# A change to a kernel

A Trainium2 kernel in Tile. Each change is traced through the code before it is run; then its result is given, and at the end why.

## The inputs

From the reference program:

~~~python
kernel_name = 'mk_gps_d1_gnn_r16_cd2c35'
~~~

The reference program's inputs, by name, type and shape:

~~~text
x: float32 [625, 1024]
src: int32 [20000]
dst: int32 [20000]
L0_gnn_W_self0: float32 [1024, 1024]
L0_gnn_W_neigh0: float32 [1024, 1024]
L0_gnn_b0: float32 [1024]
L0_gnn_W_self1: float32 [1024, 1024]
L0_gnn_W_neigh1: float32 [1024, 1024]
L0_gnn_b1: float32 [1024]
L0_mix_Wq: float32 [1024, 1024]
L0_mix_Wk: float32 [1024, 1024]
L0_mix_Wv: float32 [1024, 1024]
L0_mix_Wo: float32 [1024, 1024]
L0_mix_bo: float32 [1024]
L0_ffn_router_w: float32 [1024, 8]
L0_ffn_w1: float32 [8, 1024, 1024]
L0_ffn_w2: float32 [8, 1024, 1024]
L0_ffn_shared_gate_up: float32 [1024, 2048]
L0_ffn_shared_down: float32 [1024, 1024]
L0_ffn_shared_gate_w: float32 [1024, 1]
~~~

## The kernel

This version passes the check below. Parts that the changes do not touch are left out, as marked.

~~~python
from contextlib import ExitStack
import concourse.bass as bass
import concourse.tile as tile
from concourse import mybir
from concourse.bass import ds
from concourse._compat import with_exitstack
from concourse.masks import make_identity
F32 = mybir.dt.float32
F32R = mybir.dt.float32r
F16 = mybir.dt.float16
BF16 = mybir.dt.bfloat16
I32 = mybir.dt.int32
# ... lines 13 to 16 left out
N = 625
T = 128
NT = -(-N // T)
NP = N + 1
D = 1024
KT = D // 128
# ... lines 23 to 30 left out
BITS = 5
HW = 313
RING = 40
NE = 8
CAPS = (224, 224, 224, 160, 160, 160, 128, 128)
WIDE = 6
REG = sum(CAPS)
OVB = 8
ROWS = REG + OVB * 128
SPARE = NT * T - N
ALL = ROWS + -(-2 * SPARE // 32) * 32
TURNED = [(half, 2 * g + u) for g in range(2) for half in range(2) for u in range(2)]
RANKS = (0, 1, 2, 6, 3, 4, 5, 7)
WARM = 20
MORE = 3
PARTS = ((0, 314), (314, 312))
EPS = 1e-5
MAGIC = 1.5 * 2.0 ** 23
def rows(t):
    return slice(0, min(T, N - t * T))
def cols(t):
    return slice(t * T, min((t + 1) * T, N))
def pieces(t):
    n = min(T, N - t * T)
    m = n // 16 * 16
    return [(slice(t * T + a, t * T + b), slice(a, b)) for a, b in ((0, m), (m, n)) if b > a]
@with_exitstack
def gps_layer(ctx: ExitStack, tc: tile.TileContext, x, src, dst,
              ws0, wn0, b0, ws1, wn1, b1, wq, wk, wv, wo, bo,
              router_w, w1, w2, sgu, sdown, sgw, out):
    nc = tc.nc
    const = ctx.enter_context(tc.tile_pool(name="const", bufs=1))
    big = ctx.enter_context(tc.tile_pool(name="big", bufs=6))
    wts = ctx.enter_context(tc.tile_pool(name="wts", bufs=3))
    tmp = ctx.enter_context(tc.tile_pool(name="tmp", bufs=5))
    small = ctx.enter_context(tc.tile_pool(name="small", bufs=4))
    psum = ctx.enter_context(tc.tile_pool(name="psum", bufs=8, space=bass.MemoryType.PSUM))
    dram = ctx.enter_context(tc.tile_pool(name="dram", bufs=1, space=bass.MemoryType.DRAM))
    def slot_t(name, dt=F32R):
        t = big.tile([128, KT, XP], dt, name=name, tag="big")
        return t
    def slot_n(name, dt=F32):
        t = big.tile([128, NT, D], dt, name=name, tag="big")
        return t
    def bank(name="ps"):
        return psum.tile([128, 512], F32, name=name, tag="ps")
    def split(srcap, hi, lo, eng=None, order=lambda ins: ins):
        return (order(nc.scalar.copy(hi, srcap)), order((eng or nc.vector).tensor_sub(lo, srcap, hi.bitcast(F32))))
    class Stream:
        def __init__(self, ahead, pair=None):
            self.pair, self.one, self.ready = pair, None, []
            self.todo, self.loaded, self.ahead, self.raw = [], 0, ahead, {}
            self.used = 0
            self.stop, self.more = None, None
        def add(self, ap):
            self.todo.append(ap)
        def load(self, upto):
            while self.loaded < min(upto, len(self.todo), self.stop or upto):
                ap = self.todo[self.loaded]
                if callable(ap):
                    ap = self.todo[self.loaded] = ap()
                if self.one is not None:
                    r = self.one
                elif self.more is not None and self.loaded % 2:
                    r = self.more.tile([128, D], F32, name="wmore", tag="wmore", bufs=MORE)
                else:
                    r = wts.tile([128, D], F32, name="wraw", tag="wraw")
                v = r.rearrange("p (a b) -> p a b", b=ap.shape[2])
                dma = nc.sync.dma_start(v, ap)
                if self.loaded < 3:
                    tc.keep_in_program_order(dma)
                self.raw[self.loaded] = r
                self.loaded += 1
        def next(self, eng=None, **order):
            if self.ready:
                return self.ready.pop(0)
            i = self.used
            self.used += 1
            self.load(max(i + self.ahead, i + 1))
            ap = self.todo[i]
            r = self.raw.pop(i)
            if self.pair is not None:
                hi, lo = self.pair[:, i % 2, 0, :], self.pair[:, i % 2, 1, :]
            else:
                hi = wts.tile([128, D], F32R, name="whi", tag="whi")
                lo = wts.tile([128, D], F32R, name="wlo", tag="wlo")
            split(r, hi, lo, eng, **order)
            b = ap.shape[2]
            return (hi.rearrange("p (a b) -> p a b", b=b), lo.rearrange("p (a b) -> p a b", b=b))
    st = Stream(3)
    def cols_ap(w, o):
        return w.rearrange("(k p) n -> p k n", p=128)[:, :, o * 128:(o + 1) * 128]
    def rows_ap(w, half, u):
        return w.rearrange("(k p) n -> p k n", p=128)[:, 2 * u:2 * u + 2, half * 512:(half + 1) * 512]
    def row_aps(w):
        return [rows_ap(w, half, u) for half in range(2) for u in range(4)]
    def pair_aps(w):
        v = w.rearrange("(k p) n -> p k n", p=128)
        return [v[:, 4 * g:4 * g + 4, q * 256:(q + 1) * 256] for q in range(4) for g in range(2)]
    def add_ws(w, base=0):
        for o in range(KT):
            st.add(cols_ap(w, base + o))
    def add_ts(w):
        for ap in row_aps(w):
            st.add(ap)
    add_ws(wk)
# ... lines 137 to 144 stand in the diff
        st.add(cols_ap(sgu, o))
        st.add(cols_ap(sgu, KT + o))
    def turned_aps(w):
        return [rows_ap(w, half, u) for half, u in TURNED]
    turns, turn_v = None, {}
    def ranked(w, aps, r, i):
        if r not in turn_v:
            turn_v[r] = nc.sync.value_load(turns[0:1, r:r + 1], min_val=0, max_val=NE - 1)
        return aps(w[ds(turn_v[r], 1)].rearrange("e k n -> (e k) n"))[i]
    for r in RANKS:
        for w, aps in ((w1, pair_aps), (w2, row_aps)) if r < WIDE else ((w1, row_aps), (w2, turned_aps)):
            for i in range(8):
                st.add(lambda w=w, aps=aps, r=r, i=i: ranked(w, aps, r, i))
    st.stop = len(st.todo)
    add_ts(sdown)
    def ts_half(xh, xl, accs, first=True, last=True, step=None):
        for u in range(4):
            wh, wl = st.next()
            for t in range(NT):
                c, acc = cols(t), accs[t][rows(t), :]
                for k in range(2):
                    kt = 2 * u + k
                    f = first and kt == 0
                    s = last and kt == KT - 1
                    nc.tensor.matmul(acc, xh[:, kt, c], wh[:, k, :], start=f, stop=False)
                    nc.tensor.matmul(acc, xh[:, kt, c], wl[:, k, :], start=False, stop=False)
                    nc.tensor.matmul(acc, xl[:, kt, c], wh[:, k, :], start=False, stop=s)
            if step:
                step(u)
    def ws_tile(xh, xl, accs, parts, last=True, w=None, step=None):
        wh, wl = w or st.next()
        for kt in range(KT):
            for (c0, n), ps in zip(parts, accs):
                c = slice(c0, c0 + n)
                s = last and kt == KT - 1
                nc.tensor.matmul(ps[:, :n], wh[:, kt, :], xh[:, kt, c], start=kt == 0, stop=False)
                nc.tensor.matmul(ps[:, :n], wh[:, kt, :], xl[:, kt, c], start=False, stop=False)
                nc.tensor.matmul(ps[:, :n], wl[:, kt, :], xh[:, kt, c], start=False, stop=s)
            if step:
                step()
    at_ctx = ExitStack()
    atp = at_ctx.enter_context(tc.tile_pool(name="atp", bufs=1))
    edge_ctx = ExitStack()
    edgep = edge_ctx.enter_context(tc.tile_pool(name="edgep", bufs=1))
    warm = const.tile([1, 1], F32, name="warm")
    nc.vector.memset(warm, 1.0)
# ... lines 191 to 203 left out
    def stats(xt, mv, half=None, order=None):
        st6 = half if half is not None else small.tile([128, 2, 6], F32, name="bnst")
        for h in range(2):
            if half is None:
                order(nc.vector.bn_stats(st6[:mv.shape[0], h, :], xt[:, h * 512:(h + 1) * 512]))
        (order or (lambda ins: ins))(nc.vector.bn_aggr(mv, st6[:mv.shape[0]]))
    def inv_std(var, y, z, a, order=lambda ins: ins):
        order(nc.vector.tensor_scalar(a, var, EPS, None, op0=ALU.add))
# ... lines 212 to 215 left out
        order(nc.vector.tensor_scalar(z, z, -0.5, 1.5, op0=ALU.mult, op1=ALU.add))
        order(nc.vector.tensor_mul(y, y, z))
    def normalise(eng, yt, xt, mean, y, z):
        if eng is nc.vector:
            nc.vector.tensor_scalar(yt, xt, mean, y, op0=ALU.subtract, op1=ALU.mult)
        else:
            nc.vector.scalar_tensor_tensor(z, mean, -1.0, y, op0=ALU.mult, op1=ALU.mult)
# ... lines 223 to 225 left out
    def to_t(nat, t, hi, lo, order=None, both={}):
        for g in range(2):
            ps = bank("pst").rearrange("p (a b) -> p a b", b=128)
            for k in range(4):
                kt = 4 * g + k
                tr = nc.tensor.transpose(ps[:, k, rows(t)], nat[:, kt], ident[rows(t), rows(t)])
                if order:
                    order(tr)
            done = split(ps[:, :, rows(t)], hi[:, 4 * g:4 * g + 4, cols(t)], lo[:, 4 * g:4 * g + 4, cols(t)],
                         **both)
        return done
    def pad(*tiles):
        for t in tiles:
            nc.vector.memset(t[:, :, N:NP].bitcast(F32), 0.0)
    def recip(dsttile, a, scratch):
        nc.vector.reciprocal(dsttile, a)
        nc.vector.scalar_tensor_tensor(scratch, dsttile, -1.0, a, op0=ALU.mult, op1=ALU.mult)
        nc.vector.tensor_scalar(scratch, scratch, 2.0, None, op0=ALU.add)
        nc.vector.tensor_mul(dsttile, dsttile, scratch)
    xnh, xnl = slot_t("xnh"), slot_t("xnl")
    pad(xnh, xnl)
    ei = edgep.tile([EP, 2, 2 * ET], I32, name="ei")
    xts = big.tile([128, NT, D], F32, name="xts", tag="big")
    keep = tc.keep_in_program_order
    def load_x(t):
        for r, p in pieces(t):
# ... lines 252 to 256 left out
    for t in range(2, NT):
        st.load(t - 1)
# ... lines 259 to 307 left out
    def keys_step(s):
# ... lines 309 to 317 left out
        wh, wl = wks[o]
        c0, n = ((0, 2 * T), (2 * T, NP - 2 * T))[i] if o < 3 else PARTS[i]
        c, ps = slice(c0, c0 + n), kps[0]
        for kt in range(4 * h, 4 * h + 4):
# ... lines 322 to 333 left out
        for _ in range(n):
# ... lines 335 to 395 left out
        for _ in range(n):
# ... lines 397 to 401 left out
        for _ in range(n):
# ... lines 403 to 427 left out
    hself = slot_t("hself", F32)
# ... lines 429 to 433 left out
    degs = const.tile([128, 5, NT], F32, name="degs")
# ... lines 435 to 437 left out
    def unpack():
        for s in range(NT - 1, 0, -1):
            step = 2.0 ** (BITS * (s - 2))
# ... lines 441 to 451 left out
        ps = bank("psdg")
# ... lines 453 to 463 left out
        ps = bank("psdm").rearrange("p (a b) -> p a b", b=128)
# ... lines 465 to 473 left out
    def recount():
        acc = tmp.tile([128, NP], F32, name="acc", tag="tmp")
        sep = tmp.tile([128, 2, HW], F32, name="sep", tag="tmp")
        ct = tmp.tile([128, HW], F32, name="ct", tag="tmp")
        nc.vector.tensor_tensor(edst, edst, first_dst[:ET, None, :, None].to_broadcast([ET, 2, NG, CH // 2]), op=ALU.add)
        nc.vector.tensor_scalar(field[:ET], esrc, float(HW), None, op0=ALU.is_ge)
        nc.vector.scalar_tensor_tensor(esrc, field[:ET], -float(HW), esrc, op0=ALU.mult, op1=ALU.add)
        nc.vector.tensor_scalar(field[:ET], field[:ET], 4095.0, 1.0, op0=ALU.mult, op1=ALU.add)
        with tc.For_i(0, NT, 1) as r:
            nc.vector.memset(acc, 0.0)
            with tc.For_i(0, NG, 1) as g:
                ps = bank("pa")
                for i in range(CH):
                    h = tmp.tile([128, WIN + HW + 1], F16, name="hrare", tag="tmp")
                    nc.vector.tensor_scalar(h[:ET, :WIN], iota[:ET, :WIN], edst[:, i // 8, ds(g, 1), i % 8], None, op0=ALU.is_equal)
                    nc.vector.tensor_scalar(h[:ET, WIN:WIN + HW], iota[:ET, :HW], esrc[:, i // 8, ds(g, 1), i % 8],
                                            field[:ET, i // 8, ds(g, 1), i % 8], op0=ALU.is_equal, op1=ALU.mult)
                    nc.tensor.matmul(ps[:, :HW], h[:ET, :WIN], h[:ET, WIN:WIN + HW], start=i == 0, stop=i == CH - 1)
                nc.scalar.activation(ct, ps[:, :HW], AF.Identity, bias=mid, scale=2.0 ** -12)
                nc.vector.tensor_scalar(sep[:, 1, :], ct, MAGIC, None, op0=ALU.subtract)
                nc.vector.scalar_tensor_tensor(sep[:, 0, :], sep[:, 1, :], -4096.0, ps[:, :HW],
                                               op0=ALU.mult, op1=ALU.add)
                nc.vector.tensor_add(acc, acc, sep.rearrange("p a s -> p (a s)"))
            nc.gpsimd.dma_start(ard[ds(r * WIN, WIN), :], acc)
            nc.vector.tensor_scalar(edst, edst, float(WIN), None, op0=ALU.subtract)
        for j in range(NT):
            aj = tmp.tile([128, NP], F32, name="aj", tag="tmp")
            nc.gpsimd.dma_start(aj[rows(j)], ard[cols(j), :])
            for s in range(NT):
                ps = bank("psat")
                nc.tensor.transpose(ps[rows(s), rows(j)], aj[rows(j), cols(s)], ident[rows(j), rows(j)])
                al = tmp.tile([128, T], F32R, name="al", tag="tmp")
                split(ps[rows(s), rows(j)], ath[rows(s), s, cols(j)], al[rows(s), rows(j)])
                nc.gpsimd.dma_start(atd[cols(s), cols(j)], al[rows(s), rows(j)])
        for t in range(NT):
            pt = bank("psdt")
            for s in range(NT):
                al = tmp.tile([128, T], F32R, name="al", tag="tmp")
                nc.gpsimd.dma_start(al[rows(s), rows(t)], atd[cols(s), cols(t)])
                nc.tensor.matmul(pt[rows(t), :2], ath[rows(s), s, cols(t)], two[rows(s)], start=s == 0, stop=False)
                nc.tensor.matmul(pt[rows(t), :2], al[rows(s), rows(t)], two[rows(s)], start=False, stop=s == NT - 1)
            nc.vector.tensor_copy(degs[rows(t), 0, t:t + 1], pt[rows(t), 0:1])
        inverse_degrees()
    def low_part(s):
        al = tmp.tile([128, NP], F32R, name="al", tag="tmp")
        nc.gpsimd.dma_start(al[rows(s), :N], atd[cols(s), :N])
        nc.vector.memset(al[rows(s), N:NP].bitcast(F32), 0.0)
        return al
    def inverse(t0, n):
        ps = bank("psd").rearrange("p (a b) -> p a b", b=128)
        for t in range(n):
            p = rows(t0 + t)
            nc.tensor.transpose(ps[:, t, p], degs[p, 2, t0 + t:t0 + t + 1].to_broadcast([p.stop, 128]), ident[p, p])
        c = slice(t0 * T, min((t0 + n) * T, N))
        nc.scalar.copy(dinv[:, c], ps.rearrange("p a b -> p (a b)")[:, :c.stop - c.start])
    xsd = dram.tile([ALL, D], F32, name="xsd")
    ysd = dram.tile([ALL, D], F32, name="ysd")
    zt = const.tile([128, 256], F32, name="zt")
    zrows = [(xsd, r) for r in range(0, ROWS, 256)] + [(ysd, r) for r in range(REG, ROWS, 256)]
    zrows = [(buf, r, min(256, ROWS - r)) for buf, r in zrows]
    def fill():
        for i, (buf, r, n) in enumerate(zrows):
            if i:
                nc.gpsimd.memset(zt, 0.0)
            else:
                nc.gpsimd.tensor_scalar(zt, hself[:, 7, :256], 0.0, 0.0, op0=ALU.max, op1=ALU.min)
            nc.gpsimd.dma_start(buf[r:r + n, :].rearrange("(p a) (c d) -> p (a c) d", p=128, d=256),
                                zt[:, None, :].to_broadcast([128, n // 32, 256]))
        nc.gpsimd.dma_start(ysd[ROWS:, :].rearrange("p (c d) -> p c d", d=256),
                            zt[:ALL - ROWS, None, :].to_broadcast([ALL - ROWS, 4, 256]))
    fill()
    qt = slot_t("qt", F32)
    def queries_back(half, t, q):
# ... lines 547 to 550 left out
        nc.scalar.copy(qt[:, 4 * half:4 * half + 4, cols(t)], pt[:, :, p])
    def queries(half, accs):
        for t in range(NT):
            p = rows(t)
            ps = accs[t][p, :].rearrange("p (h d) -> p h d", d=64)
            q = tmp.tile([128, 8, 64], F32, name="q", tag="tmp")
            qm = small.tile([128, 3, 8], F32, name="qm")
            nc.vector.reduce_max(qm[p, 0, :], ps, axis=AX.X)
            nc.vector.tensor_tensor(q[p], ps, qm[p, 0, :, None].to_broadcast([p.stop, 8, 64]), op=ALU.subtract)
            nc.scalar.activation(q[p], q[p], AF.Exp)
            nc.vector.reduce_sum(qm[p, 0, :], q[p], axis=AX.X)
            recip(qm[p, 1, :], qm[p, 0, :], qm[p, 2, :])
            nc.vector.tensor_tensor(q[p], q[p], qm[p, 1, :, None].to_broadcast([p.stop, 8, 64]), op=ALU.mult)
            yield half, t, q
    unpack()
    accs = [bank("psq") for _ in range(NT)]
    ts_half(xnh, xnl, accs)
    back = iter(list(queries(0, accs)))
    def queries_step(u):
        for a in (next(back, None), next(back, None)):
# ... lines 571 to 576 left out
    accs = [bank("psq") for _ in range(NT)]
    ts_half(xnh, xnl, accs, step=queries_step)
    back = iter(list(queries(1, accs)))
    mid_ctx = ExitStack()
    midp = mid_ctx.enter_context(tc.tile_pool(name="midp", bufs=1))
    dinv = midp.tile([128, NP], F32, name="dinv")
    def values_step(half, u):
        if half == 0:
            for a in (next(back, None), next(back, None)):
                if a:
                    queries_back(*a)
        elif u > 1:
            inverse(*((0, NT - 1), (NT - 1, 1))[u - 2])
    vnat = None
    for half in range(2):
        accs = [bank("psv") for _ in range(NT)]
        ts_half(xnh, xnl, accs, step=lambda u: values_step(half, u))
        vnat = vnat or slot_n("vnat")
        for t in range(NT):
            (nc.scalar.copy if t % 2 else nc.vector.tensor_copy)(
                vnat[rows(t), t, half * 512:(half + 1) * 512], accs[t][rows(t), :])
    recip(krs, ksum, kscr)
    nc.vector.tensor_scalar(krs, krs, 0.125, None, op0=ALU.mult)
    cbd = midp.tile([128, KT, 128], F32, name="cbd")
    nc.gpsimd.memset(cbd, 0.0)
    for o in range(KT):
        ps = bank("psc")
        for t in range(NT):
            c = slice(o * 128, (o + 1) * 128)
            nc.tensor.matmul(ps[:, :128], knat[rows(t), t, c], vnat[rows(t), t, c], start=t == 0, stop=t == NT - 1)
# ... lines 607 to 617 stand in the diff
            n = min(n, N - c0)
            ps = bank("psa")
            nc.tensor.matmul(ps[:, :n], cbd[:, o, :], qt[:, o, c0:c0 + n], start=True, stop=True)
            split(ps[:, :n], aoh[:, o, c0:c0 + n], aol[:, o, c0:c0 + n])
    bsums = big.tile([128, 2, D], F32, name="bsums", tag="big")
    bsum = bsums[:, 0, :]
    nc.gpsimd.dma_start(bsum[:T], b1[None, :].to_broadcast([T, D]))
    nc.gpsimd.dma_start(bsums[:T, 1, :], bo[None, :].to_broadcast([T, D]))
    nc.gpsimd.tensor_add(bsum[:T], bsum[:T], bsums[:T, 1, :])
    accd = dram.tile([N, D], F32, name="accd")
# ... lines 628 to 634 stand in the diff
            for r, q in pieces(t):
                nc.gpsimd.dma_start(xr[q], x[r, hs])
            nc.gpsimd.tensor_add(xr[p], xr[p], bsum[p, hs])
# ... lines 638 to 664 stand in the diff
        nc.vector.scalar_tensor_tensor(htl[:, o, :N], hr[:, :N], 0.0, hth[:, o, :N].bitcast(F32),
                                       op0=ALU.max, op1=ALU.subtract)
    hrs = None
    for group in ((0, 1, 2), (3, 4, 5), (6, 7)):
        accs = {o: [bank("psag") for _ in PARTS] for o in group}
        def part(o, s, g, a, start=False, stop=False):
            for (c0, n), ps in zip(PARTS, accs[o]):
                nc.tensor.matmul(ps[:, :n], g[rows(s), s, o * 128:(o + 1) * 128], a[rows(s), s, c0:c0 + n],
                                 start=start, stop=stop)
        for o in group:
            part(o, 0, g0h, ath, start=True)
        for o in group:
            part(o, 0, g0l, ath)
            for s in range(1, NT):
                part(o, s, g0h, ath)
                part(o, s, g0l, ath, stop=s == NT - 1)
            hr = tmp.tile([128, NP], F32, name="hr", tag="tmp")
            for (c0, n), ps in zip(PARTS, accs[o]):
                c = slice(c0, min(c0 + n, N))
                nc.vector.tensor_mul(hr[:, c], ps[:, :min(n, N - c0)], dinv[:, c])
            nc.vector.tensor_add(hr[:, :N], hr[:, :N], hself[:, o, :N])
            nc.scalar.activation(hth[:, o, :N], hr[:, :N], AF.Relu)
            if o:
                hidden_low(o - 1, hrs)
            hrs = hr
    hidden_low(KT - 1, hrs)
# ... lines 691 to 716 stand in the diff
            to_t(by_k(xfn[rows(t), t, :]), t, xfh, xfl, tc.keep_in_program_order)
    def last_mean(group, before=(), after={}):
        accs = {t: [bank("psm") for _ in range(2)] for t in group}
        def mean(t, s, a, g, start=False, stop=False):
            for h in range(2):
                nc.tensor.matmul(accs[t][h][rows(t), :], a[rows(s), s, cols(t)], g[rows(s), s, h * 512:(h + 1) * 512],
                                 start=start, stop=stop)
        for t in group:
            mean(t, 0, ath, g1h, start=True)
        for t in group:
            mean(t, 0, ath, g1l)
            for s in range(1, NT):
                if (t, s) == (group[0], 2):
                    turn(before)
                mean(t, s, ath, g1h)
                mean(t, s, ath, g1l, stop=s == NT - 1)
            for h in range(2):
                p = rows(t)
                xh = x2[p, t, h * 512:(h + 1) * 512]
                nc.vector.scalar_tensor_tensor(xh, accs[t][h][p, :], degs[p, 2, t:t + 1], xh,
                                               op0=ALU.mult, op1=ALU.add)
                nc.vector.bn_stats(xst[p, t, h, :], xh)
            last_norm(t)
            turn(after.get(t, ()))
    xfh, xfl, xfn = slot_t("xfh"), slot_t("xfl"), slot_n("xfn")
    nc.gpsimd.memset(xfn[96:, NT - 1, :], 0.0)
    pad(xfh, xfl)
    def last_norm(t):
# ... lines 745 to 748 left out
        normalise(nc.scalar if t < NT - 1 else nc.vector, by_k(xfn[p, t, :]),
                  x2[p, t, :].rearrange("p (k c) -> p k c", k=KT), lnv[p, t, 0:1], y, z)
# ... lines 751 to 755 left out
    late = ctx.enter_context(tc.tile_pool(name="late", bufs=1))
    rwf = late.tile([128, KT, 10], F32, name="rwf")
    nc.gpsimd.memset(rwf, 0.0)
    nc.gpsimd.dma_start(rwf[:, :, 0:NE], router_w.rearrange("(k p) e -> p k e", p=128))
    nc.gpsimd.dma_start(rwf[:, :, NE:NE + 1], sgw.rearrange("(k p) e -> p k e", p=128))
    rwp = late.tile([128, KT, 2, 10], F32R, name="rwp")
    rwz = late.tile([128, KT, 2, 10], F32R, name="rwz")
    split(rwf, rwp[:, :, 0, :], rwp[:, :, 1, :])
# ... lines 764 to 766 left out
    nc.gpsimd.memset(lgt[:, NP:], 0.0)
    def logits():
        for c0, n in PARTS:
            ps = bank("psr")
            c = slice(c0, c0 + n)
            for kt in range(KT):
                nc.tensor.matmul(ps[:20, :n], rwp[:, kt], xfh[:, kt, c], start=kt == 0, stop=False)
                nc.tensor.matmul(ps[:20, :n], rwz[:, kt], xfl[:, kt, c], start=False, stop=kt == KT - 1)
            nc.vector.tensor_copy(lgt[:20, c], ps[:20, :n])
    SPARTS = ((0, 3 * T), (3 * T, NP - 3 * T))
    def shared_mul(o, g, u):
        for i, (c0, n) in enumerate(SPARTS):
            n = min(n, N - c0)
            sx = tmp.tile([128, 3 * T], F32, name="sgt", tag="tmp")
            nc.scalar.activation(sx[:, :n], g[i][:, :n], AF.Silu)
            nc.vector.tensor_mul(sx[:, :n], sx[:, :n], u[i][:, :n])
            split(sx[:, :n], sth[:, o, c0:c0 + n], stl[:, o, c0:c0 + n])
    wg, wu = st.next(), st.next()
# ... lines 785 to 794 left out
    sth, stl = slot_t("sth"), slot_t("stl")
    shared_mul(0, ga, up)
    it8 = late.tile([128, NE], F32, name="it8")
    nc.gpsimd.iota(it8, pattern=[[1, NE]], base=0, channel_multiplier=0,
# ... lines 799 to 801 left out
    before = late.tile([128, 128], BF16, name="before")
# ... lines 803 to 805 left out
    nc.vector.tensor_scalar(before, jp, 0.0, None, op0=ALU.is_gt)
# ... lines 807 to 815 left out
    def expert_load(row, n):
        xb = late.tile([128, 2 * D], F32, name="xb")
        if n == 128:
            after_scatters(nc.gpsimd.dma_start(xb[:, :D], xsd[ds(row, 128), :]))
        else:
            for q in range(4):
                after_scatters(nc.gpsimd.dma_start(
                    xb[q * 32:(q + 1) * 32, :8 * n].rearrange("r (t f) -> r t f", f=256),
                    xsd[ds(row, n), q * 256:(q + 1) * 256].rearrange("(t r) f -> r t f", r=32)))
        return xb
    def expert_in(xb, n):
        if n == 128:
            xs = big.tile([128, 2, KT, 128], F32R, name="xs", tag="big")
            for g in range(2):
                ps = bank("psxt").rearrange("p (a b) -> p a b", b=128)
                for k in range(4):
                    nc.tensor.transpose(ps[:, k, :], by_k(xb[:, :D])[:, 4 * g + k], ident)
                split(ps, xs[:, 0, 4 * g:4 * g + 4, :], xs[:, 1, 4 * g:4 * g + 4, :])
        else:
            xs = big.tile([128, KT, 2, n], F32R, name="xs", tag="big")
            for t0 in range(0, n // 32, 4):
                tb = min(4, n // 32 - t0)
                rows = xb[:, 256 * t0:256 * (t0 + tb)].rearrange("p (t c k) -> p t k c", k=KT, c=32)
                c = slice(32 * t0, 32 * (t0 + tb))
                for g in range(2):
                    k = slice(4 * g, 4 * g + 4)
                    raw = tmp.tile([128, 4, 32 * tb], F32, name="raw", tag="tmp")
                    tc.keep_in_program_order(nc.vector.transpose(
                        raw.rearrange("p k (t r) -> p t k r", r=32), rows[:, :, k]))
                    split(raw, xs[:, k, 0, c], xs[:, k, 1, c], nc.gpsimd)
        return xs
# ... lines 847 to 851 left out
    for o in range(1, KT):
# ... lines 853 to 881 left out
        if o == 3:
# ... lines 883 to 890 left out
            rk = rt("rk", NT + 1, NE)
            nc.vector.tensor_copy(rk[:T], psn[:T, :NT + 1, :])
            cnt = rk[:T, NT, :]
            key, rank = rt("key", NE), rt("rank", NE)
            above = rt("above", NE, NE)
            nc.vector.scalar_tensor_tensor(key[:T], cnt, float(NE), it8[:T], op0=ALU.mult, op1=ALU.subtract)
            nc.vector.tensor_tensor(above[:T], r8(key[:T]), c8(key[:T]), op=ALU.is_gt)
            nc.vector.reduce_sum(rank[:T], above[:T], axis=AX.X)
            base, cap = rt("base", NE), rt("cap", NE)
            ovn, ovt, over = rt("ovn", NE), rt("ovt", NE), rt("over", NE)
            nc.vector.tensor_scalar(base[:T], rank[:T], float(CAPS[0]), None, op0=ALU.mult)
            nc.vector.memset(cap[:T], float(CAPS[0]))
            for r in range(1, NE):
                less = CAPS[r - 1] - CAPS[r]
                if less:
                    nc.vector.tensor_scalar(ovt[:T], rank[:T], float(r), 0.0, op0=ALU.subtract, op1=ALU.max)
                    nc.vector.scalar_tensor_tensor(base[:T], ovt[:T], -float(less), base[:T], op0=ALU.mult, op1=ALU.add)
                    nc.vector.tensor_scalar(ovt[:T], rank[:T], float(r), None, op0=ALU.is_ge)
                    nc.vector.scalar_tensor_tensor(cap[:T], ovt[:T], -float(less), cap[:T], op0=ALU.mult, op1=ALU.add)
            nc.vector.tensor_sub(over[:T], cnt, cap[:T])
            nc.vector.tensor_scalar(ovn[:T], over[:T], 0.0, None, op0=ALU.is_gt)
            for m in range(1, 4):
                nc.vector.scalar_tensor_tensor(ovn[:T], over[:T], 128.0 * m, ovn[:T], op0=ALU.is_gt, op1=ALU.add)
            ovb = rt("ovb", NE + 1)
            nc.vector.memset(ovb, 0.0)
            for e in range(NE):
                nc.vector.tensor_add(ovb[:T, e + 1:e + 2], ovb[:T, e:e + 1], ovn[:T, e:e + 1])
            nc.vector.tensor_scalar(ovt[:T], ovb[:T, :NE], 128.0, float(REG), op0=ALU.mult, op1=ALU.add)
            nc.vector.tensor_sub(ovt[:T], ovt[:T], cap[:T])
            nc.vector.tensor_sub(ovt[:T], ovt[:T], base[:T])
            sm, sl = rt("sm", NT, NE), rt("sl", NT, NE)
            nc.vector.tensor_tensor(sm[:T], rk[:T, :NT, :], b8(cap[:T]), op=ALU.is_ge)
            nc.vector.tensor_tensor(sm[:T], sm[:T], b8(ovt[:T]), op=ALU.mult)
            nc.vector.tensor_add(sm[:T], sm[:T], rk[:T, :NT, :])
            nc.vector.tensor_tensor(sm[:T], sm[:T], b8(base[:T]), op=ALU.add)
            slot = [rt(f"slot{k}", NT, dt=I32) for k in range(2)]
# ... lines 927 to 929 left out
            for k in range(2):
                nc.gpsimd.tensor_scalar(token[:, 1 + k, :], token[:, 0, :], float(N), None, op0=ALU.is_ge)
                nc.gpsimd.tensor_scalar(slf, token[:, 0, :], float(ROWS + k * SPARE - N), None, op0=ALU.add)
                nc.gpsimd.tensor_mul(token[:, 1 + k, :], token[:, 1 + k, :], slf)
            nc.gpsimd.tensor_scalar(token[:, 0, :], token[:, 0, :], float(N), None, op0=ALU.is_lt)
            for k in range(2):
                nc.vector.tensor_mul(sl[:T], sm[:T], oh[k][:T])
                nc.vector.reduce_sum(slf[:T], sl[:T], axis=AX.X)
                nc.vector.tensor_mul(slf, slf, token[:, 0, :])
                nc.vector.tensor_add(slot[k], slf, token[:, 1 + k, :])
            oe, oi = rt("oe", OVB), rt("oi", OVB + 1, dt=I32)
            for j in range(OVB):
                nc.vector.tensor_scalar(ovn[:1], ovb[:1, 1:], float(j), None, op0=ALU.is_le)
                nc.vector.reduce_sum(oe[:1, j:j + 1], ovn[:1], axis=AX.X)
            nc.vector.tensor_scalar(oi[:1, :OVB], oe[:1], float(NE - 1), None, op0=ALU.min)
            nc.vector.tensor_copy(oi[:1, OVB:], ovb[:1, NE:])
            nc.vector.tensor_tensor(above[:1], r8(rank[:1], 1), c8(it8[:1], 1), op=ALU.is_equal)
            nc.vector.tensor_tensor(above[:1], above[:1], r8(it8[:1], 1), op=ALU.mult)
            nc.vector.reduce_sum(key[:1], above[:1], axis=AX.X)
            nc.vector.tensor_copy(turns[:1], key[:1])
            for t in range(NT):
                for k in range(2):
                    sc = nc.gpsimd.indirect_dma_start(
                        out=xsd[:, :], out_offset=bass.IndirectOffsetOnAxis(ap=slot[k][:, t:t + 1], axis=0),
                        in_=xfn[:, t, :], in_offset=None)
                    tc.declare_no_dep(sc.ins, group="scatter", reason="every slot is written once")
                    tc.add_to_no_dep_group("scatter", sc.ins)
                    scatters.append(sc.ins.name)
        ga = [bank("psga") for _ in SPARTS]
        ws_tile(xfh, xfl, ga, SPARTS)
        up = [bank("psup") for _ in SPARTS]
        ws_tile(xfh, xfl, up, SPARTS)
        if o == KT - 1:
            xs = expert_in(expert_load(first(RANKS[0]), CAPS[RANKS[0]]), CAPS[RANKS[0]])
        shared_mul(o, ga, up)
    st.more, st.ahead = late, 3 + MORE
# ... lines 966 to 973 stand in the diff
                wh, wl = st.next()
                for a in range(2):
                    for k in range(4):
                        kt = 4 * g + k
                        c = slice(a * 128, (a + 1) * 128)
                        def low():
                            nc.tensor.matmul(ps[a][:, :n], wl[:, k, c], xs[:, kt, 0, :], start=False, stop=False)
                        if kt == KT - 1:
                            low()
                        nc.tensor.matmul(ps[a][:, :2 * n], wh[:, k, c], xs[:, kt], start=kt == 0, stop=kt == KT - 1)
                        if kt < KT - 1:
                            low()
            s = tmp.tile([128, 2, n], F32, name="set", tag="tmp")
            for a in range(2):
                nc.scalar.copy(s[:, a, :], ps[a][:, n:2 * n])
                nc.vector.tensor_add(s[:, a, :], ps[a][:, :n], s[:, a, :])
            nc.scalar.activation(s, s, AF.Silu)
            h2 = he[:, 2 * q:2 * q + 2]
            if beside:
                nc.scalar.copy(h2[:, :, :n], s)
# ... lines 994 to 1000 stand in the diff
            for u in range(4):
                wh, wl = st.next()
                rows_product(accs[0], lambda kt, p: he[:, kt, p * main:p * main + 128], u, wh, wl)
                if beside:
                    for k in range(2):
                        kt = 2 * u + k
                        f, e = kt == 0, kt == KT - 1
                        both = (accs[1][:2 * rest], he[:, kt, 128:128 + 2 * rest], wh[:, k, :])
                        low = (accs[1][:rest], he[:, kt, 128:n], wl[:, k, :])
# ... lines 1010 to 1016 stand in the diff
                nc.scalar.copy(y[:rest], accs[1][rest:2 * rest])
                nc.vector.tensor_add(y[:rest], accs[1][:rest], y[:rest])
            else:
                nc.vector.tensor_copy(y[:rest], accs[1][:rest])
            nc.gpsimd.dma_start(ysd[ds(row + 128, rest), half * 512:(half + 1) * 512], y[:rest])
        return r
    def expert_out(row, accs, half, copy):
        for b, acc in enumerate(accs):
            y = tmp.tile([128, 512], F32, name="y", tag="tmp")
            copy(y, acc)
            nc.gpsimd.dma_start(ysd[ds(row + b * 128, 128), half * 512:(half + 1) * 512], y)
    def rows_product(acc, h, u, wh, wl):
        for k in range(2):
            kt = 2 * u + k
            nc.tensor.matmul(acc, h(kt, 0), wh[:, k, :], start=kt == 0, stop=False)
            nc.tensor.matmul(acc, h(kt, 0), wl[:, k, :], start=False, stop=False)
            nc.tensor.matmul(acc, h(kt, 1), wh[:, k, :], start=False, stop=kt == KT - 1)
    def expert_narrow(row, xs, nxt, between=None):
        he = big.tile([128, 2, KT, 128], F32R, name="he", tag="big")
        s = [None, None]
        def turn(g):
            ps = bank("psht").rearrange("p (a b) -> p a b", b=128)
            for k in range(4):
                nc.tensor.transpose(ps[:, k, :], s[g][:, k * 128:(k + 1) * 128], ident)
            split(ps, he[:, 0, 4 * g:4 * g + 4, :], he[:, 1, 4 * g:4 * g + 4, :])
        for half in range(2):
            acc = bank("pse")
            for u in range(4):
                wh, wl = nxt()
                rows_product(acc, lambda kt, p: xs[:, p, kt], u, wh, wl)
                if half and u == 0:
                    turn(0)
            s[half] = tmp.tile([128, 512], F32, name="set", tag="tmp")
            nc.scalar.activation(s[half], acc, AF.Silu)
        r = between() if between else None
        accs = [bank("psy") for _ in range(2)]
        for i, (half, u) in enumerate(TURNED):
            wh, wl = nxt()
            rows_product(accs[half], lambda kt, p: he[:, p, kt], u, wh, wl)
            if i == 0:
                turn(1)
        for half in range(2):
            expert_out(row, accs[half:half + 1], half, nc.scalar.copy)
        return r
    for i, r in enumerate(RANKS):
        between = None
        if i < NE - 1:
            n = CAPS[RANKS[i + 1]]
            xb = expert_load(first(RANKS[i + 1]), n)
            between = lambda: expert_in(xb, n)
        if r < WIDE:
            xs = expert_wide(first(r), CAPS[r], xs, between)
        else:
# ... lines 1070 to 1099 stand in the diff
            for k in range(2):
                nc.vector.scalar_tensor_tensor(o, ys[k][r, t, hs], top[r, t, k:k + 1], o, op0=ALU.mult, op1=ALU.add)
            nc.vector.scalar_tensor_tensor(o, accs[t][r, :], sg[r, t:t + 1], o, op0=ALU.mult, op1=ALU.add)
            for r, p in pieces(t):
                nc.sync.dma_start(out[r, hs], x2[p, t, hs])
_INS = ['x', 'src', 'dst', 'L0_gnn_W_self0', 'L0_gnn_W_neigh0', 'L0_gnn_b0', 'L0_gnn_W_self1',
        'L0_gnn_W_neigh1', 'L0_gnn_b1', 'L0_mix_Wq', 'L0_mix_Wk', 'L0_mix_Wv', 'L0_mix_Wo', 'L0_mix_bo',
        'L0_ffn_router_w', 'L0_ffn_w1', 'L0_ffn_w2', 'L0_ffn_shared_gate_up', 'L0_ffn_shared_down',
        'L0_ffn_shared_gate_w']
_OUTS = [((N, D), 'float32')]
def kernel(**inputs):
    import numpy as _np
    import concourse.bacc as _bacc
    import concourse.tile as _tile
    from concourse import mybir as _mybir
# ... lines 1115 to 1129 left out
~~~

## The check

Each version is built for the chip and then run in the instruction-level simulator with its race detector on. The run must end, and the outputs must be finite and agree with the reference within bounds. A version can fail by a data race, a semaphore race, a deadlock, NaN or inf, wrong values, a read of memory that it has not written, or a refusal by the build. The simulator fills memory that was never written with NaN and refuses most reads of bytes that still belong to an earlier tile. Tile gives a tile its slot at its first write; tiles of one tag take their slots in the order in which the code first writes them, while other ready work may be reordered; a deadlock over slots is found when the kernel is built.

## Change 1, to the kernel above

~~~diff
--- before.py
+++ after.py
@@ -137,8 +137,8 @@
     add_ws(ws0)
     add_ts(wq)
     add_ts(wv)
+    add_ts(wn0)
     add_ts(wo)
-    add_ts(wn0)
     add_ts(wn1)
     add_ts(ws1)
     for o in range(KT):
@@ -607,11 +607,35 @@
         for h in range(2):
             r = slice(h * 64, (h + 1) * 64)
             nc.vector.tensor_scalar(cbd[r, o, r], ps[r, r], krs[r, o:o + 1], None, op0=ALU.mult)
+    def neighbours(xh, xl, gh, gl):
+        for half in range(2):
+            hs = slice(half * 512, (half + 1) * 512)
+            accs = [bank("psg") for _ in range(NT)]
+            ts_half(xh, xl, accs)
+            for t in range(NT):
+                split(accs[t][rows(t), :], gh[rows(t), t, hs], gl[rows(t), t, hs])
+    g0h, g0l = slot_n("g0h", F32R), slot_n("g0l", F32R)
+    neighbours(xnh, xnl, g0h, g0l)
     rare_v = nc.values_load(rare[0:1, 0:1], min_val=0, max_val=2)
-    with tc.If(rare_v > 0, preferred_fallthrough_block=False):
-        recount()
-        inverse(0, NT - 1)
-        inverse(NT - 1, 1)
+    def low_parts():
+        for s in range(NT):
+            al = low_part(s)
+            for o in range(KT):
+                for c0, n in PARTS:
+                    ps = bank("pslo")
+                    c = slice(c0, min(c0 + n, N))
+                    nc.tensor.matmul(ps[:, :n], g0h[rows(s), s, o * 128:(o + 1) * 128], al[rows(s), c0:c0 + n],
+                                     start=True, stop=True)
+                    lt = tmp.tile([128, NP], F32, name="lt", tag="tmp")
+                    nc.vector.tensor_mul(lt[:, c], ps[:, :min(n, N - c0)], dinv[:, c])
+                    nc.vector.tensor_add(hself[:, o, c], hself[:, o, c], lt[:, c])
+    def recount_step(half, u):
+        if (half, u) == (1, 1):
+            with tc.If(rare_v > 0, preferred_fallthrough_block=False):
+                recount()
+                inverse(0, NT - 1)
+                inverse(NT - 1, 1)
+                low_parts()
     aoh, aol = slot_t("aoh"), slot_t("aol")
     for o in range(KT):
         for c0, n in PARTS:
@@ -628,7 +652,7 @@
     for half in range(2):
         hs = slice(half * 512, (half + 1) * 512)
         accs = [bank("pso") for _ in range(NT)]
-        ts_half(aoh, aol, accs)
+        ts_half(aoh, aol, accs, step=lambda u: recount_step(half, u))
         for t in range(NT):
             xr = tmp.tile([128, 512], F32, name="xr", tag="tmp")
             p = rows(t)
@@ -638,27 +662,6 @@
             nc.vector.tensor_add(xr[p], accs[t][p, :], xr[p])
             for r, q in pieces(t):
                 nc.gpsimd.dma_start(accd[r, hs], xr[q])
-    def neighbours(xh, xl, gh, gl):
-        for half in range(2):
-            hs = slice(half * 512, (half + 1) * 512)
-            accs = [bank("psg") for _ in range(NT)]
-            ts_half(xh, xl, accs)
-            for t in range(NT):
-                split(accs[t][rows(t), :], gh[rows(t), t, hs], gl[rows(t), t, hs])
-    g0h, g0l = slot_n("g0h", F32R), slot_n("g0l", F32R)
-    neighbours(xnh, xnl, g0h, g0l)
-    with tc.If(rare_v > 0, preferred_fallthrough_block=False):
-        for s in range(NT):
-            al = low_part(s)
-            for o in range(KT):
-                for c0, n in PARTS:
-                    ps = bank("pslo")
-                    c = slice(c0, min(c0 + n, N))
-                    nc.tensor.matmul(ps[:, :n], g0h[rows(s), s, o * 128:(o + 1) * 128], al[rows(s), c0:c0 + n],
-                                     start=True, stop=True)
-                    lt = tmp.tile([128, NP], F32, name="lt", tag="tmp")
-                    nc.vector.tensor_mul(lt[:, c], ps[:, :min(n, N - c0)], dinv[:, c])
-                    nc.vector.tensor_add(hself[:, o, c], hself[:, o, c], lt[:, c])
     hth, htl = slot_t("hth"), slot_t("htl")
     pad(hth, htl)
     def hidden_low(o, hr):
@@ -691,26 +694,30 @@
     g1h, g1l = slot_n("g1h", F32R), slot_n("g1l", F32R)
     neighbours(hth, htl, g1h, g1l)
     x2 = slot_n("x2")
+    def mean_low_step(half, u):
+        if (half, u) != (1, 1):
+            return
+        with tc.If(rare_v > 0, preferred_fallthrough_block=False):
+            for s in range(NT):
+                al = low_part(s)
+                for t in range(NT):
+                    for h in range(2):
+                        hs = slice(h * 512, (h + 1) * 512)
+                        ps = bank("pslo")
+                        p = rows(t)
+                        nc.tensor.matmul(ps[p, :], al[rows(s), cols(t)], g1h[rows(s), s, hs], start=True, stop=True)
+                        nc.vector.scalar_tensor_tensor(x2[p, t, hs], ps[p, :], degs[p, 2, t:t + 1], x2[p, t, hs],
+                                                       op0=ALU.mult, op1=ALU.add)
     for half in range(2):
         hs = slice(half * 512, (half + 1) * 512)
         accs = [bank("psx") for _ in range(NT)]
-        ts_half(hth, htl, accs)
+        for t in range(NT):
+            for r, q in pieces(t):
+                nc.gpsimd.dma_start(x2[q, t, hs], accd[r, hs])
+        ts_half(hth, htl, accs, step=lambda u: mean_low_step(half, u))
         for t in range(NT):
             p = rows(t)
-            for r, q in pieces(t):
-                nc.gpsimd.dma_start(x2[q, t, hs], accd[r, hs])
             nc.vector.tensor_add(x2[p, t, hs], accs[t][p, :], x2[p, t, hs])
-    with tc.If(rare_v > 0, preferred_fallthrough_block=False):
-        for s in range(NT):
-            al = low_part(s)
-            for t in range(NT):
-                for half in range(2):
-                    hs = slice(half * 512, (half + 1) * 512)
-                    ps = bank("pslo")
-                    p = rows(t)
-                    nc.tensor.matmul(ps[p, :], al[rows(s), cols(t)], g1h[rows(s), s, hs], start=True, stop=True)
-                    nc.vector.scalar_tensor_tensor(x2[p, t, hs], ps[p, :], degs[p, 2, t:t + 1], x2[p, t, hs],
-                                                   op0=ALU.mult, op1=ALU.add)
     xst = const.tile([128, NT, 2, 6], F32, name="xst")
     def turn(tiles):
         for t in tiles:
@@ -966,8 +973,8 @@
     def expert_wide(row, n, xs, between):
         rest = n - 128
         beside = rest <= 64
-        he = big.tile([128, KT, 2 * n], F32R, name="he", tag="big")
-        main, more = n + (rest if beside else 0), n + (0 if beside else 128)
+        he = big.tile([128, KT, 384 if beside else 512], F32R, name="he", tag="big")
+        main, more = 256, n if beside else 384
         for q in range(KT // 2):
             ps = [bank("pse") for _ in range(2)]
             for g in range(2):
@@ -994,7 +1001,7 @@
                 for a0, b0, m in ((0, main, 128), (128, more, rest)):
                     nc.vector.tensor_sub(h2[:, :, b0:b0 + m], s[:, :, a0:a0 + m], h2[:, :, a0:a0 + m].bitcast(F32))
             else:
-                split(s, h2[:, :, :n], h2[:, :, n:])
+                split(s, h2[:, :, :n], h2[:, :, 256:256 + n])
         r = between() if between else None
         for half in range(2):
             accs = [bank("psy") for _ in range(2)]
@@ -1010,7 +1017,7 @@
                         for m in (low, both) if e else (both, low):
                             nc.tensor.matmul(*m, start=f and m is both, stop=e and m is both)
                 else:
-                    rows_product(accs[1][:rest], lambda kt, p: he[:, kt, 128 + p * n:n + p * n], u, wh, wl)
+                    rows_product(accs[1][:rest], lambda kt, p: he[:, kt, 128 + p * 256:n + p * 256], u, wh, wl)
             expert_out(row, accs[:1], half, nc.vector.tensor_copy)
             y = tmp.tile([128, 512], F32, name="y", tag="tmp")
             if beside:
@@ -1070,30 +1077,35 @@
             xs = expert_narrow(first(r), xs, st.next, between)
     st.stop = None
     st.load(st.used + st.ahead)
-    st.ready = [st.next(), st.next()]
     n_over = nc.values_load(oi[0:1, OVB:OVB + 1], min_val=0, max_val=OVB)
-    with tc.If(n_over > 0):
-        with tc.For_i(0, n_over, 1) as j:
-            ej = nc.values_load(oi[0:1, ds(j, 1)], min_val=0, max_val=NE - 1)
-            row = REG + j * 128
-            ovw = big.tile([128, 2, 2, D], F32R, name="ovw", tag="big")
-            ov = Stream(1, pair=ovw)
-            for w, aps in ((w1, row_aps), (w2, turned_aps)):
-                for a in aps(w[ds(ej, 1)].rearrange("e k n -> (e k) n")):
-                    ov.add(a)
-            xb = expert_load(row, 128)
-            ov.one = xb[:, D:]
-            expert_narrow(row, expert_in(xb, 128), ov.next)
+    def beyond():
+        with tc.If(n_over > 0, preferred_fallthrough_block=False):
+            with tc.For_i(0, n_over, 1) as j:
+                ej = nc.values_load(oi[0:1, ds(j, 1)], min_val=0, max_val=NE - 1)
+                row = REG + j * 128
+                ovw = big.tile([128, 2, 2, D], F32R, name="ovw", tag="big")
+                ov = Stream(1, pair=ovw)
+                for w, aps in ((w1, row_aps), (w2, turned_aps)):
+                    for a in aps(w[ds(ej, 1)].rearrange("e k n -> (e k) n")):
+                        ov.add(a)
+                xb = expert_load(row, 128)
+                ov.one = xb[:, D:]
+                expert_narrow(row, expert_in(xb, 128), ov.next)
     ys = [slot_n(f"ys{k}") for k in range(2)]
-    for t in range(NT):
-        for k in range(2):
-            nc.gpsimd.indirect_dma_start(
-                out=ys[k][:, t, :], out_offset=None, in_=ysd[:, :],
-                in_offset=bass.IndirectOffsetOnAxis(ap=slot[k][:, t:t + 1], axis=0))
+    def gather():
+        for t in range(NT):
+            for k in range(2):
+                nc.gpsimd.indirect_dma_start(
+                    out=ys[k][:, t, :], out_offset=None, in_=ysd[:, :],
+                    in_offset=bass.IndirectOffsetOnAxis(ap=slot[k][:, t:t + 1], axis=0))
+    def last_step(half, u):
+        if (half, u) == (0, 0):
+            beyond()
+            gather()
     for half in range(2):
         hs = slice(half * 512, (half + 1) * 512)
         accs = [bank("psz") for _ in range(NT)]
-        ts_half(sth, stl, accs)
+        ts_half(sth, stl, accs, step=lambda u: last_step(half, u))
         for t in range(NT):
             r = rows(t)
             o = x2[r, t, hs]
~~~

### Trace

1. Hunks in order.
- Stream order: `add_ts(wn0)` moves before `add_ts(wo)`; tags wraw, whi, wlo.
- `neighbours` for layer 0, with `g0h`, `g0l` (tag big), moves before attention. `recount()`, both `inverse` calls and the low part move into `recount_step`.
- The Wo product gets `step=recount_step`, so an `If` stands inside an open accumulation of 5 banks.
- The old `neighbours` and the old low part are removed.
- `mean_low_step` holds the second low part; the loads of `x2` from `accd` move ahead of `ts_half`.
- `he` is [128, 8, 384 or 512]; `main`, `more`, the split offset and the row lambda change.
- `st.ready` prefetch goes; the overflow loop and gather run from `last_step` at (0, 0), with 5 `psz` banks open.

2. Does each product take its own weights? `add` order is now wk, ws0, wq, wv, wn0, wo, wn1, ws1. Uses after the values: `neighbours(xnh, xnl, ...)` takes 8 of wn0, the `pso` halves take 8 of wo, `neighbours(hth, htl, ...)` takes wn1, the `psx` halves take ws1. The `next` calls line up, since no step body calls `st.next`.

3. Six big slots. After the values the printed live set is `xnh`, `xnl`, `hself`, `qt`, `knat`, `vnat`: six. Can `g0h`, `g0l` get slots? `knat` and `vnat` are last read by the `cbd` matmuls, which precede `neighbours`, so their slots come free. The live set is then `xnh`, `xnl`, `hself`, `qt`, `g0h`, `g0l`. `aoh`, `aol` need two: `xnh`, `xnl` have their last reader in `neighbours`, whose matmuls do not need `aoh`. `bsums` takes `qt`'s slot after the attention product. `hth`, `htl` take those of `aoh`, `aol` at `pad(hth, htl)`, after Wo. `g1h`, `g1l`, `x2` follow when `hself`, `g0h`, `g0l`, `bsums` are done. First-write order agrees with release order everywhere; no cycle.

4. PSUM in `recount_step`, 8 slots. Trip (1, 1): the 5 `pso` banks of half 1 were first written at u = 0, so 3 slots remain, some still held by half 0 until `nc.vector.tensor_add(xr[p], accs[t][p, :], xr[p])`, which lies earlier and waits on nothing in the `If`. Inside, `pa`, `psat`, `psdt`, `psd`, `pslo` are live one at a time, or a few in rotation; one slot would be enough. Does a `start=True` there wipe the open group's bits? The Trainium skill's PSUM page says that the clear covers the 2 KiB bank of the output and only that bank; two live tiles never share a bank, so the `pso` sums survive.

5. tmp, 5 slots, in `recount`: `acc` live and `hrare` rotating over the other 4, with `ct` and `sep` first written after the matmuls. `xr` of half 0 is older and drains by its DMA; `xr` of half 1 is written after the `If`. `low_parts` needs `al` and `lt`. It closes.

6. Data of the rare path. `recount` rewrites `ath`, `atd`, `degs`; `inverse` rewrites `dinv`; `low_parts` then reads `al` from `atd`, `g0h`, the new `dinv`, and adds into `hself`. The later readers of `ath` and `dinv` are in the hidden loop, and `last_mean` reads `ath` too. `neighbours` reads neither, so its move ahead is harmless. Do the pools of `edst`, `esrc`, `field` still exist? The printed lines from the old place of `recount` through the Wo loop close no context. `rare_v` was already used across a longer stretch before.

7. `mean_low_step`. At (1, 1), `x2[p, t, hs]` is read for h = 0 and h = 1. Half 0: DMA of `accd`, then `tensor_add(x2, accs, x2)` at the end of half 0. Half 1: the DMA is emitted before `ts_half` of half 1, therefore before the step, and `pieces(t)` covers all of `rows(t)`: t = 0 gives 128 rows, t = 4 gives 112 + 1 = 113. The low part is added, then `accs` on top: a sum of the same three terms. The DRAM page's reads of `accd` follow its writes through tracked DRAM tile accesses, whose completion Tile waits for. `pslo` again has 3 slots beside 5 `psx`.

8. `he`, n = 160 (`beside`, rest 32): main 256, more 160. High at 0..160, low of the first 128 rows at 256..384, low of the rest at 160..192. `he[:, kt, 128:128 + 2 * rest]` reads 128..192: high rest, low rest, adjacent as needed. `p * main` reads 256..384, ending at width 384.

9. n = 224 (rest 96): split puts low at 256..480 of 512. `p * main` with p = 1 reads 256..384; `128 + 256 : 224 + 256` reads 384..480. Gap 224..256 is never read. Bytes: 8 × 512 × 4 = 16384, under the 20480 of `slot_n` in the same tag.

10. `beyond` at (0, 0): 5 `psz` banks are written at u = 0, so 3 remain. `expert_in`: two `psxt` in turn. First product: `pse` of half 0; then `pse` of half 1 with `psht` of `turn(0)`: two. Second product: `psy[0]` written at i = 0, `turn(1)` takes `psht`, `psy[1]` first written at i = 2. Is `pse` of half 1 still held as a fourth? Its activation into `s[1]` precedes the transposes of `turn(1)` and needs none of these banks, so it releases. Peak three out of three. Does any of the three wait on a `psz` bank? No line inside reads `accs` of `psz`.

11. Big slots in `beyond`: `sth`, `stl`, `x2` live, plus `ovw`, `xs`, `he`: exactly six. `ys` tiles are created beforehand but first written in `gather`, after `beyond`, when the loop's three are free. Final: five live. The order by first write, not by the `slot_n` call, closes this.

12. Stream at the end. `st.load(st.used + st.ahead)` loads at most 6: 3 `wraw`, 3 `wmore`. `ts_half` takes one pair, then the step. The `ov` stream uses `ovw` and `xb[:, D:]`, no wts slot. A prefetched `st` buffer held across the loop blocks nothing in it. `st.next` afterwards waits for splits that lie earlier in the code. No circle.

13. `gather` reads `ysd` after the expert and overflow writes in code order, and `ys` is read after `ts_half` returns, so both dependences stand. Zeros in the spare rows still come from `fill`. Closures: `row`, `ej`, `xb` are local to `beyond`; no earlier lambda is left that needs them.

14. Forecast. Every place closes. The riskiest access is the overflow expert's use of PSUM beside the open `psz` group, closed by `nc.scalar.activation(s[half], acc, AF.Silu)` freeing the fourth bank before `turn(1)`. The remaining doubt is in dynamic loops inside an open accumulation group, on which the printed code shows no conflict. A pass is expected.

Verdict before the run: it passes the check (chance of passing: 83 in 100).

### Result

The version deadlocked.

~~~text
DeadlockException: Deadlock detected!
Tile pa_3587 (needed by I-3554, BassTileConditionalBlock from kernel.py::634) is waiting for a slot of tag 'ps' of pool 'psum' (bufs=8); only 5 of that tag's slots are held (by pso_3477, pso_3478, pso_3479, pso_3480, pso_3481), but this control-flow block can't start until as many are free as its body uses.
Tile whi_4801 (needed by I-4803, InstTensorCopy from kernel.py::78) is waiting for a slot of tag 'whi' (without tag= or offset=, a tile's tag is its name) of pool 'wts' (bufs=3); all of that tag's slots are held by whi_4693, whi_4729, whi_4765.
Tile wraw_4850 (needed by I-4851, InstDMACopy from kernel.py::99) is waiting for a slot of tag 'wraw' (without tag= or offset=, a tile's tag is its name) of pool 'wts' (bufs=3); all of that tag's slots are held by wraw_4727, wraw_4763, wraw_4799.
If the tiles on a line above must be live at the same time, raise bufs= for their tag or give some of them another tag.
  line 1137, in kernel: with _tile.TileContext(nc) as tc:
~~~

## Trying a fix

The first message line says that five `pso` banks hold tag `ps`, so three of its 8 slots remain, and that the `If` waits for as many as its body uses. The body takes one `pa`, 25 `psat`, 5 `psdt`, 2 `psd` and 80 `pslo` tiles: far more than three. The call at `(1, 1)` set it off. The `pso` banks leave only through `xr`, whose `tmp` tiles come after the body's, so neither side moves. The `whi` and `wraw` lines, from pool `wts`, are likely later weights queued behind this. One repair is to bound each body to three banks while the block stays in the product. `mean_low_step` (50 `pslo` beside 5 `psx`) and `beyond` (eight banks beside 5 `psz`) have the same slip. Reused tiles do this; PSUM has no ninth bank.

~~~diff
--- before.py
+++ after.py
@@ -73,5 +73,11 @@
         t = big.tile([128, NT, D], dt, name=name, tag="big")
         return t
+    spare = []
+    def spares(k):
+        spare[:] = [psum.tile([128, 512], F32, name=f"spare{i}", tag="ps") for i in range(k)]
     def bank(name="ps"):
+        if spare:
+            spare.append(spare.pop(0))
+            return spare[-1]
         return psum.tile([128, 512], F32, name=name, tag="ps")
     def split(srcap, hi, lo, eng=None, order=lambda ins: ins):
@@ -497,4 +503,5 @@
             nc.gpsimd.dma_start(ard[ds(r * WIN, WIN), :], acc)
             nc.vector.tensor_scalar(edst, edst, float(WIN), None, op0=ALU.subtract)
+        spares(2)
         for j in range(NT):
             aj = tmp.tile([128, NP], F32, name="aj", tag="tmp")
@@ -637,4 +644,5 @@
                 inverse(NT - 1, 1)
                 low_parts()
+                spare.clear()
     aoh, aol = slot_t("aoh"), slot_t("aol")
     for o in range(KT):
@@ -699,4 +707,5 @@
             return
         with tc.If(rare_v > 0, preferred_fallthrough_block=False):
+            lows = [bank("pslo") for _ in range(2)]
             for s in range(NT):
                 al = low_part(s)
@@ -704,5 +713,5 @@
                     for h in range(2):
                         hs = slice(h * 512, (h + 1) * 512)
-                        ps = bank("pslo")
+                        ps = lows[h]
                         p = rows(t)
                         nc.tensor.matmul(ps[p, :], al[rows(s), cols(t)], g1h[rows(s), s, hs], start=True, stop=True)
@@ -1084,4 +1093,5 @@
                 ej = nc.values_load(oi[0:1, ds(j, 1)], min_val=0, max_val=NE - 1)
                 row = REG + j * 128
+                spares(3)
                 ovw = big.tile([128, 2, 2, D], F32R, name="ovw", tag="big")
                 ov = Stream(1, pair=ovw)
@@ -1092,4 +1102,5 @@
                 ov.one = xb[:, D:]
                 expert_narrow(row, expert_in(xb, 128), ov.next)
+                spare.clear()
     ys = [slot_n(f"ys{k}") for k in range(2)]
     def gather():
~~~

The bodies now name three, two and three banks: `pa` plus two spares, two `lows`, and three spares in `beyond`, each beside five open sums. In `beyond` the rotation gives `pse` and `psy` banks whose earlier readers come first in the code, and `turn(1)` gets the bank that neither `psy` holds. Tile orders the reuses. The remaining risks are a bank used in the left-out `inverse_degrees`, and a shortage in `tmp` or `big` that this fault hid; the counts there fit. Chance of passing: 77 in 100.

The patched version passed the check.

The run confirms that the build now orders the blocks and the check passes; the patched version was not run on a chip. The patch cures the fault and keeps all three blocks inside their products. Their bodies give up rotation over eight banks, so more reuses wait for earlier readers. The hunks for `mean_low_step` and `beyond` are not proven alone, since the message named only the `recount` block. Whether the inputs enter the branches is not printed.

## Why change 1 failed

The `pso` sums, still open around the block, are held in just that way.

Before the change, no product was open around these blocks. The `If` with `recount()` stood before `aoh`, the low parts stood between products, and the overflow loop stood before `psz`, so no open sums limited the banks that a body could claim.

On a chip. The build stops while the instructions are being ordered, so no program exists and nothing reaches a chip.

The trace in hindsight. Step 4 visited the right place and closed it wrongly: "live one at a time, or a few in rotation; one slot would be enough". It took the least number of banks that the body could live on, while a block claims at its start what its body uses. Asking how many banks the body claims at its start would have raised this.

Step 7's "`pslo` again has 3 slots" and step 10's "Peak three out of three" rest on the same minimum. The message names neither block, so no run shows that either would have stopped the build. Step 10's peak is still a sound count of banks live at once: the patched version makes it binding by handing out three tiles in turn.

Step 14's "Every place closes" falls with step 4, and the step named the overflow loop as the riskiest place. Its remaining doubt, "dynamic loops inside an open accumulation group", touches the `recount` block, which has two `For_i` loops inside the open `pso` group, but it asks about a conflict and not about slots.

To carry over. When a Tile `If` or loop is moved to where tiles stay held until after it, as inside an open accumulation, compare the slots left free in each tag with what the whole block may claim at its start, not with the fewest its body could live on.
